# A change to a kernel

A Trainium2 kernel in raw Bass. Each change is traced through the code before it is run; then its result is given, and at the end why.

## The inputs

From the reference program:

~~~python
kernel_name = 'mk_adj_seq_d1_adj_r2_2232e3'
_drawn_inputs = setup_inputs
def setup_inputs(seed: int=0):
    np.random.seed(seed)
    _w = jnp.asarray
    def _rec_inputs():
        import jax
        import jax.numpy as jnp
        _gk = jax.random.key(seed)
        x = -0.0005207 + 1.001 * jax.random.normal(jax.random.fold_in(_gk, 1), (64, 128, 256), jnp.float32)
        _a = jax.random.bernoulli(jax.random.fold_in(_gk, 2), 0.0625, (64, 128, 128))
        _a = jnp.logical_or(_a, jnp.swapaxes(_a, -1, -2))
        _a = jnp.logical_or(_a, jnp.eye(128, dtype=bool))
        adj = _a.astype(jnp.int32)
        return (x, adj)
    x, adj = _rec_inputs()
    def _L0_gnn_setup():
        import jax, jax.numpy as jnp
        import numpy as np
        B, S, D, H = (2, 1024, 256, 8)
        HD = D // H
        EPS = 1e-05
        def _ln(x, g, b):
            mu = jnp.mean(x, axis=-1, keepdims=True)
            var = jnp.mean((x - mu) ** 2, axis=-1, keepdims=True)
            return (x - mu) * jax.lax.rsqrt(var + EPS) * g + b
        key = jax.random.key(seed)
        ks = jax.random.split(key, 16)
        x = jax.random.normal(ks[0], (B, S, D), dtype=jnp.float32)
        adj = jax.random.randint(ks[1], (B, S, S), 0, 2, dtype=jnp.int32)
        adj = adj.at[:, jnp.arange(S), jnp.arange(S)].set(1)
        edge_attr = jax.random.normal(ks[2], (B, S, S), dtype=jnp.float32)
        sc = 1.0 / np.sqrt(D)
        p = lambda k, shp: jax.random.normal(k, shp, dtype=jnp.float32) * sc
        return {'x': x, 'adj_matrix': adj, 'edge_attr_matrix': edge_attr, 'ln1_g': jnp.ones((D,)), 'ln1_b': jnp.zeros((D,)), 'ln2_g': jnp.ones((D,)), 'ln2_b': jnp.zeros((D,)), 'wq': p(ks[3], (D, D)), 'bq': jnp.zeros((D,)), 'wk': p(ks[4], (D, D)), 'bk': jnp.zeros((D,)), 'wv': p(ks[5], (D, D)), 'bv': jnp.zeros((D,)), 'wo': p(ks[6], (D, D)), 'bo': jnp.zeros((D,)), 'w1': p(ks[7], (D, 4 * D)), 'b1': jnp.zeros((4 * D,)), 'w2': p(ks[8], (4 * D, D)), 'b2': jnp.zeros((D,))}
    _L0_gnn_all = _L0_gnn_setup()
    _L0_gnn_in = {k: v for k, v in _L0_gnn_all.items() if k in ('ln1_g', 'ln1_b', 'ln2_g', 'ln2_b', 'wq', 'bq', 'wk', 'bk', 'wv', 'bv', 'wo', 'bo', 'w1', 'b1', 'w2', 'b2')}
    del _L0_gnn_all
    return {'x': x, 'adj': adj, 'L0_gnn_ln1_g': _L0_gnn_in['ln1_g'], 'L0_gnn_ln1_b': _L0_gnn_in['ln1_b'], 'L0_gnn_ln2_g': _L0_gnn_in['ln2_g'], 'L0_gnn_ln2_b': _L0_gnn_in['ln2_b'], 'L0_gnn_wq': _L0_gnn_in['wq'], 'L0_gnn_bq': _L0_gnn_in['bq'], 'L0_gnn_wk': _L0_gnn_in['wk'], 'L0_gnn_bk': _L0_gnn_in['bk'], 'L0_gnn_wv': _L0_gnn_in['wv'], 'L0_gnn_bv': _L0_gnn_in['bv'], 'L0_gnn_wo': _L0_gnn_in['wo'], 'L0_gnn_bo': _L0_gnn_in['bo'], 'L0_gnn_w1': _L0_gnn_in['w1'], 'L0_gnn_b1': _L0_gnn_in['b1'], 'L0_gnn_w2': _L0_gnn_in['w2'], 'L0_gnn_b2': _L0_gnn_in['b2']}
def setup_inputs(seed=0):
    import zlib
    import numpy as np
    out = dict(_drawn_inputs(seed))
    spreads = {'L0_gnn_ln1_g': (1.0, 0.2),
     'L0_gnn_ln1_b': (0.0, 0.1),
     'L0_gnn_ln2_g': (1.0, 0.2),
     'L0_gnn_ln2_b': (0.0, 0.1),
     'L0_gnn_bq': (0.0, 0.267),
     'L0_gnn_bk': (0.0, 0.8),
     'L0_gnn_bv': (0.0, 0.1),
     'L0_gnn_bo': (0.0, 0.1),
     'L0_gnn_b1': (0.0, 0.1),
     'L0_gnn_b2': (0.0, 0.1)}
    factors = {}
    for name, (base, spread) in spreads.items():
        noise = np.random.default_rng([zlib.crc32(name.encode()), seed]).standard_normal(out[name].shape)
        drawn = base * np.exp(spread * noise) if base else spread * noise
        out[name] = jnp.asarray(drawn.astype(out[name].dtype))
    for name, factor in factors.items():
        out[name] = (out[name] * factor).astype(out[name].dtype)
    return out
~~~

## The kernel

This version passes the check below. Parts that the changes do not touch are left out, as marked.

~~~python
from contextlib import ExitStack
import concourse.bass as bass
from concourse import mybir
ALU = mybir.AluOpType
ACT = mybir.ActivationFunctionType
F32 = mybir.dt.float32
F32R = mybir.dt.float32r
I32 = mybir.dt.int32
P = 128
D = 256
DC = D // P
NH = 8
HD = D // NH
HC = P // HD
FF = 4 * D
FC = FF // P
GG = 4
T = GG * P
HB = 4
EPS = 1e-5
SCALE = float(HD) ** -0.5
MASKED = 1e30
UNIT = 8
def gnn_layer(nc, x, adj, ln1_g, ln1_b, ln2_g, ln2_b, wq, bq, wk, bk, wv, bv, wo, bo, w1, b1, w2, b2, out):
    NG = x.shape[0] // GG
# ... lines 26 to 28 left out
    ROWS = T // UNIT
    with ExitStack() as ctx:
        def sb(name, shape, dt=F32):
            return ctx.enter_context(nc.sbuf_tensor(name, shape, dt))
        def sem(name):
            return ctx.enter_context(nc.semaphore(name))
        raw = {n: sb(f"{n}_raw", [P, s[0], s[1]]) for n, s in
               dict(wq=(DC, D), wk=(DC, D), wv=(DC, D), wo=(DC, D), w1=(DC, FF), w2=(FC, D)).items()}
        hi = {n: sb(f"{n}_hi", list(t.shape), F32R) for n, t in raw.items()}
        lo = {n: sb(f"{n}_lo", list(t.shape), F32R) for n, t in raw.items()}
        ln_cols = sb("ln_cols", [P, 4, DC])
        bias_in = sb("bias_in", [P, 3 * DC + FC])
        bias_col = sb("bias_col", [P, 3 * DC + FC])
        bq_scaled = sb("bq_scaled", [P, DC])
        bo_row = sb("bo_row", [P, D])
# ... lines 44 to 84 left out
        att = ctx.enter_context(nc.psum_tensor("att", [P, 4, 512], F32))
        step = ctx.enter_context(nc.psum_tensor("step", [P, 2, 512], F32))
        mlp = ctx.enter_context(nc.psum_tensor("mlp", [P, 2, 512], F32))
# ... lines 88 to 90 left out
        p_ident, p_const = sem("p_ident"), sem("p_const")
        a_whi, d_wlo = sem("a_whi"), sem("d_wlo")
        s_bcol, d_bcol, s_bo, d_bo = sem("s_bcol"), sem("d_bcol"), sem("s_bo"), sem("d_bo")
# ... lines 94 to 106 left out
        PER = UNIT // GG
        HALF = UNIT // DC
        def wait(eng, semaphore, value):
            if not isinstance(value, int) or value > 0:
                eng.wait_ge(semaphore, value)
        def split_product(psum, w, n_from, n_to, a_hi, a_lo, k, first, last, skip=False):
            for t, (l, r) in enumerate(((lo[w], a_hi), (hi[w], a_lo), (hi[w], a_hi))):
                mm = nc.tensor.matmul(psum, l[:, k, n_from:n_to], r, start=first and t == 0, stop=last and t == 2)
            return mm
        def split_product_rows(psum, a_hi, a_lo, w, k, first, last, skip=False):
            for t, (l, r) in enumerate(((a_hi, lo[w]), (a_lo, hi[w]), (a_hi, hi[w]))):
                mm = nc.tensor.matmul(psum, l, r[:, k, :], start=first and t == 0, stop=last and t == 2,
                                      skip_group_check=skip)
            return mm
        block = ctx.enter_context(nc.Block())
        FIRST, LAST = 3, NG - 2
        def pipeline(eng, body):
            for i in range(FIRST):
                body(UNIT * i, lambda k: 0 <= i + k < NG)
            with eng.Fori(UNIT * FIRST, UNIT * LAST + 1, UNIT) as base:
                body(base, lambda k: True)
            for i in range(LAST + 1, NG + 2):
                body(UNIT * i, lambda k: 0 <= i + k < NG)
        @block.sync
        def _(sp):
            def load_x(g):
                sp.dma_start(x_in[:, :, :], xs[bass.ds(g * ROWS, T), :].rearrange("(j p) d -> p j d", p=P)).then_inc(dma_x, 16)
            def load_adj(g):
                sp.dma_start(adj_in[:, :, :], adjs[bass.ds(g * ROWS, T), :].rearrange("(j p) d -> p j d", p=P)).then_inc(dma_adj, 16)
            load_x(0)
            with nc.allow_non_contiguous_dma(reason="vectors onto partitions, once"):
                for n, vec in enumerate((ln1_g, ln1_b, ln2_g, ln2_b)):
                    sp.dma_start(ln_cols[:, n, :], vec.rearrange("(k p) -> p k", p=P)).then_inc(dma_small, 16)
                for n, vec in enumerate((bq, bk, bv, b1)):
                    k = vec.shape[0] // P
                    sp.dma_start(bias_in[:, DC * n:DC * n + k], vec.rearrange("(k p) -> p k", p=P)).then_inc(dma_small, 16)
            for dst, vec in ((bo_row, bo), (b2_row, b2)):
                sp.dma_start(dst[:, :], vec.rearrange("(a d) -> a d", a=1).to_broadcast([P, D])).then_inc(dma_small, 16)
            for n, w in (("wq", wq), ("wk", wk), ("wv", wv)):
                sp.dma_start(raw[n][:, :, :], w.rearrange("(k p) n -> p k n", p=P)).then_inc(dma_qkv, 16)
            load_adj(0)
            for n, w in (("wo", wo), ("w1", w1), ("w2", w2)):
                sp.dma_start(raw[n][:, :, :], w.rearrange("(k p) n -> p k n", p=P)).then_inc(dma_rest, 16)
            def body(base, has):
                if has(1):
                    sp.wait_ge(d_nx, base + UNIT)
                    sp.wait_ge(p_xbo, base + UNIT)
                    sp.sem_inc(sp_alone, 1)
                    load_x(base + UNIT)
                    sp.wait_ge(d_bias, base + UNIT)
                    sp.sem_inc(sp_alone, 1)
                    load_adj(base + UNIT)
                if has(-2):
                    sp.wait_ge(d_y, base - UNIT)
                    sp.sem_inc(sp_alone, 1)
                    sp.dma_start(outs[bass.ds((base - 2 * UNIT) * ROWS, T), :].rearrange("(j p) d -> p j d", p=P),
                                 y[:, :, :]).then_inc(dma_out, 16)
            pipeline(sp, body)
            sp.wait_ge(dma_out, 16 * NG)
        @block.gpsimd
        def _(pool):
            pool.memset(ident[:, :], 0.0).then_inc(p_const, 1)
            pool.memset(eps_t[:, :], EPS).then_inc(p_const, 1)
            pool.memset(mhalf[:, :], -0.5).then_inc(p_const, 1)
            pool.wait_ge(p_const, 3)
            pool.affine_select(out=ident[:, :], in_=ident[:, :], compare_op=ALU.not_equal, fill=1.0, base=0,
                               pattern=[[-1, P]], channel_multiplier=1).then_inc(p_ident, 1)
            def rstd(mv, ve, rs, js, d_mv, p_ve, p_rs, at, inc):
                j0, j1 = js
                pool.wait_ge(d_mv, at)
                pool.tensor_tensor(ve[:, j0:j1], mv[:, j0:j1, 1], eps_t[:, j0:j1], ALU.add).then_inc(p_ve, inc)
                pool.wait_ge(p_ve, at)
                pool.tensor_tensor(rs[:, j0:j1], ve[:, j0:j1], mhalf[:, j0:j1], ALU.pow).then_inc(p_rs, inc)
            def add_bo(ga, j):
                wait(pool, d_x1, ga - UNIT + PER * (j + 1))
                pool.wait_ge(dma_x, 2 * ga + 16)
                pool.tensor_tensor(x_bo[:, j, :], x_in[:, j, :], bo_row[:, :], ALU.add).then_inc(p_xbo, PER)
            def add_b2(g, j):
                pool.wait_ge(d_x1, g + PER * (j + 1))
                wait(pool, d_y, g - UNIT)
                pool.sem_inc(p_alone, 1)
                pool.tensor_tensor(x1_b2[:, bass.ds(((g // UNIT) % 2) * (GG * D) + j * D, D)], x1[:, j, :],
                                   b2_row[:, :], ALU.add).then_inc(p_x1b2, PER)
            def scale_prob(g, j):
                pool.wait_ge(d_rinv, g + PER * (j + 1))
                for half in range(2):
                    heads = slice(4 * half, 4 * half + 4)
                    pool.tensor_tensor(prob[:, j % 2, heads, :], prob[:, j % 2, heads, :],
                                       rinv[:, heads].unsqueeze(2).to_broadcast([P, 4, P]), ALU.mult).then_inc(p_prob, 1)
            def rstd2(g, j):
                rstd(mv2, ve2, rs2, (j, j + 1), d_mv2, p_ve2, p_rs2, g + PER * (j + 1), PER)
            rstd(mv1, ve1, rs1, (0, GG), d_mv1, p_ve1, p_rs1, UNIT, UNIT)
            pool.wait_ge(d_bo, 1)
            for j in range(GG):
                add_bo(0, j)
            def body(base, has):
                if has(0):
                    scale_prob(base, 0)
                if has(-1):
                    rstd2(base - UNIT, 3)
                    if has(0):
                        add_bo(base, 3)
                    add_b2(base - UNIT, 3)
                if has(0):
                    scale_prob(base, 1)
                    rstd2(base, 0)
                if has(1):
                    rstd(mv1, ve1, rs1, (0, GG), d_mv1, p_ve1, p_rs1, base + 2 * UNIT, UNIT)
                    add_bo(base + UNIT, 0)
                if has(0):
                    scale_prob(base, 2)
                    rstd2(base, 1)
                    add_b2(base, 0)
                    add_b2(base, 1)
                if has(1):
                    add_bo(base + UNIT, 1)
                if has(0):
                    scale_prob(base, 3)
                    rstd2(base, 2)
                    add_b2(base, 2)
                if has(1):
                    add_bo(base + UNIT, 2)
            pipeline(pool, body)
        @block.tensor
        def _(pe):
            pe.wait_ge(dma_small, 160)
            pe.wait_ge(dma_qkv, 48)
            pe.wait_ge(dma_rest, 48)
            col = 0
            for n, ln_b, chunks in (("wq", 1, DC), ("wk", 1, DC), ("wv", 1, DC), ("w1", 3, FC)):
                for m in range(chunks):
                    for k in range(DC):
                        mm = nc.tensor.matmul(att[:, 0, col:col + 1], raw[n][:, k, m * P:(m + 1) * P],
                                              ln_cols[:, ln_b, k:k + 1], start=(k == 0), stop=(k == DC - 1))
                    col += 1
            mm.then_inc(s_bcol, 1)
            pe.wait_ge(d_bcol, 1)
            for k in range(DC):
                mm = nc.tensor.matmul(att[:, 1, 0:D], bias_col[:, 2 * DC + k:2 * DC + k + 1].to_broadcast([P, P]),
                                      raw["wo"][:, k, :], start=(k == 0), stop=(k == DC - 1))
            mm.then_inc(s_bo, 1)
            pe.wait_ge(p_ident, 1)
            def nx_transpose(ga, k, freed=None):
                if freed is not None:
                    pe.wait_ge(a_h, freed)
                if k == 0:
                    pe.wait_ge(d_nx, ga + UNIT)
                for j in range(GG):
                    mm = nc.tensor.transpose(step[:, k, j * P:(j + 1) * P], nx[:, j, k * P:(k + 1) * P], ident[:, :])
                mm.then_inc(s_nxT, HALF)
            def project_qk(ga, m):
                if m == 0:
                    pe.wait_ge(d_nxT, ga + UNIT)
                if m >= 2:
                    pe.wait_ge(a_qk, ga + PER * (m - 1))
                w, c0 = ("wq", "wk")[m % 2], (m // 2) * P
                for k in range(DC):
                    mm = split_product(step[:, m % 2, :], w, c0, c0 + P, nxT_hi[:, k, :], nxT_lo[:, k, :], k,
                                       k == 0, k == DC - 1)
                mm.then_inc(s_qk, PER)
            def project_v(g, j):
                to = att[:, 3 if j == 3 else 2, D:2 * D]
                for k in range(DC):
                    mm = split_product_rows(to, nxT_hi[:, k, j * P:(j + 1) * P],
                                            nxT_lo[:, k, j * P:(j + 1) * P], "wv", k, k == 0, k == DC - 1)
                mm.then_inc(s_v, PER)
            def scores(g, j):
                wait(pe, d_oTlo, g + PER * (j - 1))
                for hh in (0, 1, 3, 4, 5, 7, 2, 6):
                    if j == 0 and hh in (0, 4):
                        pe.wait_ge(a_qk, g + 2 * PER * (hh // HC + 1))
                    if hh == 2:
                        wait(pe, d_x1, g + PER * (j - 1))
                    r0 = (hh % HC) * HD
                    mm = nc.tensor.matmul(att[:, hh % 4, (hh // 4) * P:(hh // 4 + 1) * P],
                                          qT[r0:r0 + HD, hh // HC, j * P:(j + 1) * P],
                                          kT[r0:r0 + HD, hh // HC, j * P:(j + 1) * P], start=True, stop=True,
                                          tile_position=(r0, 0))
                mm.then_inc(s_score, PER)
            def prob_transpose(g, j, others):
                if others is not None:
                    pe.wait_ge(d_score, others)
                else:
                    pe.wait_ge(d_x1, g + PER * j)
                for half in range(2):
                    pe.wait_ge(p_prob, g + PER * j + half + 1)
                    for i in range(4):
                        mm = nc.tensor.transpose(att[:, half, i * P:(i + 1) * P], prob[:, j % 2, 4 * half + i, :],
                                                 ident[:, :])
                    mm.then_inc(s_probT, 1)
            def weigh_values(g, j):
                if j == 1:
                    pe.wait_ge(d_v, g + 3 * PER)
                else:
                    pe.wait_ge(d_v, g + (PER if j == 0 else UNIT))
                pe.wait_ge(d_probT, g + PER * (j + 1))
                for hh in range(NH):
                    p0 = (hh % HC) * HD
                    mm = nc.tensor.matmul(att[p0:p0 + HD, 3, (hh // HC) * P:(hh // HC + 1) * P],
                                          v[:, j, hh * HD:(hh + 1) * HD], probT[:, hh, :], start=True, stop=True,
                                          tile_position=(0, p0))
                mm.then_inc(s_oT, PER)
            def project_out(g, j, v_read):
                if v_read is not None:
                    pe.wait_ge(d_v, v_read)
                pe.wait_ge(d_oTlo, g + PER * (j + 1))
                for k in range(DC):
                    mm = split_product_rows(att[:, 2, D:2 * D], oT_hi[:, k, :], oT_lo[:, k, :], "wo", k,
                                            k == 0, k == DC - 1)
                mm.then_inc(s_proj, PER)
            def n2_transpose(gc, k, freed):
                if freed is not None:
                    pe.wait_ge(a_h, freed)
                if k == 0:
                    pe.wait_ge(d_n2, gc + UNIT)
                for j in range(GG):
                    mm = nc.tensor.transpose(step[:, k, j * P:(j + 1) * P], n2[:, j, k * P:(k + 1) * P], ident[:, :])
                mm.then_inc(s_n2T, HALF)
            def mlp_up(gc, c, projected=None):
                if c == 0:
                    pe.wait_ge(d_n2T, gc + UNIT)
                if projected is not None:
                    pe.wait_ge(a_qk, projected)
                elif c >= 2:
                    pe.wait_ge(a_h, gc + c - 1)
                for k in range(DC):
                    mm = split_product(step[:, c % 2, :], "w1", c * P, (c + 1) * P, n2T_hi[:, k, :], n2T_lo[:, k, :], k,
                                       k == 0, k == DC - 1)
                mm.then_inc(s_up, 1)
            def mlp_down(gc, c):
                if c == 0:
                    wait(pe, d_y, gc)
                pe.wait_ge(d_hlo, gc + c + 1)
                for j in range(GG):
                    mm = split_product_rows(mlp[:, j // 2, (j % 2) * D:(j % 2 + 1) * D],
                                            h_hi[:, c % HB, j * P:(j + 1) * P], h_lo[:, c % HB, j * P:(j + 1) * P],
                                            "w2", c, c == 0 and j % 2 == 0, c == FC - 1, skip=True)
                mm.then_inc(s_down, 1)
            pe.wait_ge(d_wlo, 3)
            for k in range(DC):
                nx_transpose(0, k)
            for m in range(2 * DC):
                project_qk(0, m)
            pe.wait_ge(d_wlo, 6)
            pe.wait_ge(d_bo, 1)
            def body(base, has):
                before, ahead, two_ago = base - UNIT, base + UNIT, base - 2 * UNIT
                def after_scores(j):
                    return base + PER * (j + 1) if has(0) else None
                if has(0):
                    scores(base, 0)
                if has(-2):
                    mlp_up(two_ago, 5, base + UNIT if has(0) else None)
                    mlp_up(two_ago, 6)
                if has(-1):
                    prob_transpose(before, 3, after_scores(0))
                if has(-2):
                    mlp_down(two_ago, 3)
                if has(-1):
                    weigh_values(before, 3)
                if has(0):
                    if not has(-1):
                        pe.wait_ge(d_score, base + PER)
                    project_v(base, 0)
                if has(-2):
                    mlp_down(two_ago, 4)
                if has(-1):
                    project_out(before, 3, base + PER if has(0) else None)
                if has(-2):
                    mlp_up(two_ago, 7)
                if has(0):
                    if not has(-1):
                        pe.wait_ge(d_v, base + PER)
                    scores(base, 1)
                if has(-2):
                    mlp_down(two_ago, 5)
                if has(-1):
                    for k in range(DC):
                        n2_transpose(before, k, base - 2 * UNIT + 7 + k if has(-2) else None)
                if has(0):
                    prob_transpose(base, 0, after_scores(1))
                if has(-2):
                    mlp_down(two_ago, 6)
                if has(0):
                    weigh_values(base, 0)
                    project_v(base, 1)
                if has(-2):
                    mlp_down(two_ago, 7)
                if has(0):
                    project_out(base, 0, base + 2 * PER)
                if has(-1):
                    mlp_up(before, 0)
                    mlp_up(before, 1)
                if has(0):
                    scores(base, 2)
                if has(-1):
                    mlp_up(before, 2)
                    mlp_up(before, 3)
                if has(0):
                    prob_transpose(base, 1, after_scores(2))
                    project_v(base, 3)
                if has(-1):
                    mlp_down(before, 0)
                if has(0):
                    weigh_values(base, 1)
                    project_v(base, 2)
                if has(-1):
                    mlp_down(before, 1)
                if has(1):
                    nx_transpose(ahead, 0, before + 3 if has(-1) else None)
                    nx_transpose(ahead, 1, before + 4 if has(-1) else None)
                if has(0):
                    project_out(base, 1, base + UNIT)
# ... lines 420 to 433 left out
                if has(0):
                    project_out(base, 2, None)
                if has(-1):
                    mlp_up(before, 4, ahead + 3 * PER if has(1) else None)
            pipeline(pe, body)
        @block.scalar
        def _(act):
            act.wait_ge(dma_small, 160)
            act.wait_ge(dma_qkv, 48)
            for n in ("wq", "wk", "wv"):
                for k in range(DC):
                    w = act.activation(hi[n][:, k, :], raw[n][:, k, :], ACT.Identity, scale=ln_cols[:, 0, k:k + 1])
                w.then_inc(a_whi, 1)
            act.wait_ge(dma_rest, 48)
            act.copy(hi["wo"][:, :, :], raw["wo"][:, :, :]).then_inc(a_whi, 1)
            for k in range(DC):
                w = act.activation(hi["w1"][:, k, :], raw["w1"][:, k, :], ACT.Identity, scale=ln_cols[:, 2, k:k + 1])
            w.then_inc(a_whi, 1)
            act.copy(hi["w2"][:, :, :], raw["w2"][:, :, :]).then_inc(a_whi, 1)
            def nxT_high(ga, k):
                act.wait_ge(s_nxT, ga + HALF * (k + 1))
                act.copy(nxT_hi[:, k, :], step[:, k, :]).then_inc(a_nxT, HALF)
            def qk_out(ga, m):
                act.wait_ge(s_qk, ga + PER * (m + 1))
                c = m // 2
                if m % 2 == 0:
                    i = act.activation(qT[:, c, :], step[:, 0, :], ACT.Identity, bias=bq_scaled[:, c:c + 1], scale=SCALE)
                else:
                    i = act.activation(kT[:, c, :], step[:, 1, :], ACT.Identity, bias=bias_col[:, DC + c:DC + c + 1])
                i.then_inc(a_qk, PER)
            def n2T_high(gc, k):
                act.wait_ge(s_n2T, gc + HALF * (k + 1))
                act.copy(n2T_hi[:, k, :], step[:, k, :]).then_inc(a_n2T, HALF)
            def gelu(gc, c):
                act.wait_ge(s_up, gc + c + 1)
                if c >= 2:
                    act.wait_ge(d_hlo, gc + c - 1)
                act.activation(h[:, c % 2, :], step[:, c % 2, :], ACT.Gelu,
                               bias=bias_col[:, 3 * DC + c:3 * DC + c + 1]).then_inc(a_h, 1)
            def softmax(g, j):
                for half in range(2):
                    act.wait_ge(d_score, g + PER * j + half + 1)
                    for hh in range(4 * half, 4 * half + 4):
                        i = act.activation(prob[:, j % 2, hh, :], sneg[:, hh, :], ACT.Exp, bias=mneg[:, hh:hh + 1],
                                           scale=-1.0, accum_out=lsum[:, hh:hh + 1])
                    i.then_inc(a_prob, 1)
            def oT_high(g, j):
                act.wait_ge(s_oT, g + PER * (j + 1))
                act.copy(oT_hi[:, :, :], att[:, 3, 0:D].rearrange("p (c q) -> p c q", c=DC)).then_inc(a_oThi, PER)
            act.wait_ge(d_bcol, 2)
            for k in range(DC):
                nxT_high(0, k)
            for m in range(2 * DC):
                qk_out(0, m)
            def body(base, has):
                before, ahead, two_ago = base - UNIT, base + UNIT, base - 2 * UNIT
                if has(0):
                    softmax(base, 0)
                if has(-2):
                    gelu(two_ago, 5)
                if has(-1):
                    oT_high(before, 3)
                if has(-2):
                    gelu(two_ago, 6)
                    gelu(two_ago, 7)
                if has(0):
                    softmax(base, 1)
                if has(-1):
                    n2T_high(before, 0)
                    n2T_high(before, 1)
                if has(0):
                    oT_high(base, 0)
                if has(-1):
                    gelu(before, 0)
                    gelu(before, 1)
                if has(0):
                    softmax(base, 2)
                if has(-1):
                    gelu(before, 2)
                if has(0):
                    oT_high(base, 1)
                if has(-1):
                    gelu(before, 3)
                if has(1):
                    nxT_high(ahead, 0)
                    nxT_high(ahead, 1)
                if has(0):
                    softmax(base, 3)
                if has(1):
                    qk_out(ahead, 0)
                    qk_out(ahead, 1)
                if has(0):
                    oT_high(base, 2)
                if has(1):
                    qk_out(ahead, 2)
                    qk_out(ahead, 3)
                if has(-1):
                    gelu(before, 4)
            pipeline(act, body)
        @block.vector
        def _(dve):
            def low(out_, full, high):
                return dve.tensor_tensor(out_, full, high.bitcast(F32), ALU.subtract)
            def ln_stats(src, st, mv, js, d_st, d_mv, at, inc):
                for j in js:
                    i = dve.bn_stats(st[:, j, :], src[:, j, :])
                i.then_inc(d_st, inc)
                dve.wait_ge(d_st, at)
                dve.sem_inc(d_alone, 1)
                for j in js:
                    i = dve.bn_aggr(mv[:, j, :], st[:, j, :])
                i.then_inc(d_mv, inc)
            def ln1_stats(ga, half):
                dve.wait_ge(dma_x, 2 * ga + 16)
                ln_stats(x_in, st1, mv1, (2 * half, 2 * half + 1), d_st1, d_mv1, ga + HALF * (half + 1), HALF)
            def ln1_apply(ga):
                dve.wait_ge(p_rs1, ga + UNIT)
                for j in range(GG):
                    i = dve.tensor_scalar(nx[:, j, :], x_in[:, j, :], mv1[:, j, 0:1], rs1[:, j:j + 1],
                                          ALU.subtract, ALU.mult)
                i.then_inc(d_nx, UNIT)
            def nxT_low(ga, k):
                dve.wait_ge(a_nxT, ga + HALF * (k + 1))
                low(nxT_lo[:, k, :], step[:, k, :], nxT_hi[:, k, :]).then_inc(d_nxT, HALF)
            def v_out(g, j):
                dve.wait_ge(s_v, g + PER * ((0, 1, 3, 2)[j] + 1))
                dve.tensor_copy(v[:, j, :], att[:, 3 if j == 3 else 2, D:2 * D]).then_inc(d_v, PER)
            def edges(ga):
                dve.wait_ge(dma_adj, 2 * ga + 16)
                dve.tensor_scalar(adj_m[:, :, :], adj_in[:, :, :], 0.0, 1.0, ALU.is_gt, ALU.subtract).then_inc(d_adj, HALF)
                dve.scalar_tensor_tensor(out=adj_e[:, :, :], in0=adj_in[:, :, :], scalar=0.1, in1=adj_in[:, :, :],
                                         op0=ALU.mult, op1=ALU.mult).then_inc(d_adj, HALF)
                dve.wait_ge(d_adj, ga + UNIT)
                dve.scalar_tensor_tensor(out=edge_bias[:, :, :], in0=adj_m[:, :, :], scalar=MASKED, in1=adj_e[:, :, :],
                                         op0=ALU.mult, op1=ALU.add).then_inc(d_bias, UNIT)
            def score_max(g, j, half):
                if j == 0 and half == 0:
                    dve.wait_ge(d_bias, g + UNIT)
                dve.wait_ge(s_score, g + PER * (j + 1))
                dve.sem_inc(d_alone, 1)
                for hh in range(4 * half, 4 * half + 4):
                    i = dve.tensor_tensor_reduce(out=sneg[:, hh, :], in0=att[:, hh % 4, (hh // 4) * P:(hh // 4 + 1) * P],
                                                 in1=edge_bias[:, j, :], scale=-1.0, scalar=3e38, op0=ALU.add,
                                                 op1=ALU.min, accum_out=mneg[:, hh:hh + 1])
                i.then_inc(d_score, 1)
            def sums_inverse(g, j):
                dve.wait_ge(a_prob, g + PER * (j + 1))
                dve.reciprocal(rinv[:, :], lsum[:, :]).then_inc(d_rinv, PER)
            def probT_out(g, j):
                for half in range(2):
                    dve.wait_ge(s_probT, g + PER * j + half + 1)
                    dve.tensor_copy(probT[:, 4 * half:4 * half + 4, :],
                                    att[:, half, :].rearrange("p (h q) -> p h q", h=4)).then_inc(d_probT, 1)
            def oT_low(g, j):
                dve.wait_ge(a_oThi, g + PER * (j + 1))
                low(oT_lo[:, :, :], att[:, 3, 0:D].rearrange("p (c q) -> p c q", c=DC), oT_hi[:, :, :]).then_inc(d_oTlo, PER)
            def residual(g, j):
                dve.wait_ge(p_xbo, g + PER * (j + 1))
                wait(dve, p_x1b2, g - UNIT + PER * (j + 1))
                dve.wait_ge(s_proj, g + PER * (j + 1))
                dve.tensor_tensor(x1[:, j, :], att[:, 2, D:2 * D], x_bo[:, j, :], ALU.add).then_inc(d_x1, PER)
            def ln2_stats(g, j):
                dve.wait_ge(d_x1, g + PER * (j + 1))
                ln_stats(x1, st2, mv2, (j,), d_st2, d_mv2, g + PER * (j + 1), PER)
            def ln2_apply(g, j):
                dve.wait_ge(p_rs2, g + PER * (j + 1))
                dve.tensor_scalar(n2[:, j, :], x1[:, j, :], mv2[:, j, 0:1], rs2[:, j:j + 1], ALU.subtract,
                                  ALU.mult).then_inc(d_n2, PER)
            def n2T_low(gc, k):
                dve.wait_ge(a_n2T, gc + HALF * (k + 1))
                low(n2T_lo[:, k, :], step[:, k, :], n2T_hi[:, k, :]).then_inc(d_n2T, HALF)
            def h_split(gc, c):
                dve.wait_ge(a_h, gc + c + 1)
                if c >= HB:
                    dve.wait_ge(s_down, gc + c - HB + 1)
                dve.tensor_copy(h_hi[:, c % HB, :], h[:, c % 2, :]).then_inc(d_hhi, 1)
                dve.wait_ge(d_hhi, gc + c + 1)
                low(h_lo[:, c % HB, :], h[:, c % 2, :], h_hi[:, c % HB, :]).then_inc(d_hlo, 1)
            def y_out(gc, half):
                dve.wait_ge(s_down, gc + UNIT)
                if half == 0:
                    dve.wait_ge(p_x1b2, gc + UNIT)
                    wait(dve, dma_out, 2 * gc)
                resid = x1_b2[:, bass.ds(((gc // UNIT) % 2) * (GG * D) + half * 2 * D, 2 * D)]
                dve.tensor_tensor(y[:, 2 * half:2 * half + 2, :], mlp[:, half, :].rearrange("p (j d) -> p j d", j=2),
                                  resid.rearrange("p (j d) -> p j d", j=2), ALU.add).then_inc(d_y, HALF)
            ln1_stats(0, 0)
            ln1_stats(0, 1)
            dve.wait_ge(dma_small, 160)
            for m, n in enumerate(("wq", "wk", "wv")):
                dve.wait_ge(a_whi, m + 1)
                for k in range(DC):
                    i = dve.scalar_tensor_tensor(out=lo[n][:, k, :], in0=raw[n][:, k, :], scalar=ln_cols[:, 0, k:k + 1],
                                                 in1=hi[n][:, k, :].bitcast(F32), op0=ALU.mult, op1=ALU.subtract)
                i.then_inc(d_wlo, 1)
            ln1_apply(0)
            dve.wait_ge(s_bcol, 1)
            dve.tensor_tensor(bias_col[:, :], att[:, 0, 0:3 * DC + FC], bias_in[:, :], ALU.add).then_inc(d_bcol, 1)
            dve.wait_ge(d_bcol, 1)
            dve.tensor_scalar(bq_scaled[:, :], bias_col[:, 0:DC], SCALE, None, ALU.mult).then_inc(d_bcol, 1)
            dve.wait_ge(s_bo, 1)
            dve.tensor_tensor(bo_row[:, :], att[:, 1, 0:D], bo_row[:, :], ALU.add).then_inc(d_bo, 1)
            for k in range(DC):
                nxT_low(0, k)
            edges(0)
            dve.wait_ge(a_whi, 4)
            low(lo["wo"][:, :, :], raw["wo"][:, :, :], hi["wo"][:, :, :]).then_inc(d_wlo, 1)
            dve.wait_ge(a_whi, 6)
            for k in range(DC):
                i = dve.scalar_tensor_tensor(out=lo["w1"][:, k, :], in0=raw["w1"][:, k, :], scalar=ln_cols[:, 2, k:k + 1],
                                             in1=hi["w1"][:, k, :].bitcast(F32), op0=ALU.mult, op1=ALU.subtract)
            i.then_inc(d_wlo, 1)
            low(lo["w2"][:, :, :], raw["w2"][:, :, :], hi["w2"][:, :, :]).then_inc(d_wlo, 1)
            def body(base, has):
                before, ahead, two_ago = base - UNIT, base + UNIT, base - 2 * UNIT
                if has(0):
                    score_max(base, 0, 0)
                    score_max(base, 0, 1)
                if has(-2):
                    h_split(two_ago, 4)
                if has(-1):
                    probT_out(before, 3)
                if has(0):
                    sums_inverse(base, 0)
                if has(0):
                    v_out(base, 0)
                if has(-1):
                    oT_low(before, 3)
                if has(-2):
                    h_split(two_ago, 5)
                if has(-1):
                    residual(before, 3)
                    ln2_stats(before, 3)
                if has(-2):
# ... lines 668 to 710 left out
                if has(0):
                    oT_low(base, 1)
                    v_out(base, 2)
                if has(1):
                    nxT_low(ahead, 0)
                if has(0):
                    residual(base, 1)
                if has(1):
                    nxT_low(ahead, 1)
                if has(0):
                    ln2_stats(base, 1)
                if has(0):
                    score_max(base, 3, 0)
                    score_max(base, 3, 1)
                    ln2_apply(base, 1)
                if has(-1):
                    h_split(before, 2)
                if has(0):
                    probT_out(base, 2)
                    sums_inverse(base, 3)
                    oT_low(base, 2)
# ... lines 732 to 741 left out
_INS = ['x', 'adj'] + ['L0_gnn_' + n for n in ('ln1_g', 'ln1_b', 'ln2_g', 'ln2_b', 'wq', 'bq', 'wk', 'bk', 'wv', 'bv',
                                              'wo', 'bo', 'w1', 'b1', 'w2', 'b2')]
_OUTS = [((64, 128, 256), 'float32')]
def kernel(**inputs):
# ... lines 746 to 751 left out
    for name in _INS:
        a = _np.ascontiguousarray(inputs[name])
        arrays[f"in_{name}_dram"] = a
        args.append(nc.dram_tensor(f"in_{name}_dram", a.shape, _mybir.dt.from_np(a.dtype), kind="ExternalInput").ap())
    for i, (shape, dtype) in enumerate(_OUTS):
        dt = _mybir.dt.from_np(_np.dtype(dtype))
        args.append(nc.dram_tensor(f"out_{i}_dram", shape, dt, kind="ExternalOutput").ap())
# ... lines 759 to 763 left out
~~~

## The check

Each version is built for the chip and then run in the instruction-level simulator with its race detector on. The run must end, and the outputs must be finite and agree with the reference within bounds. A version can fail by a data race, a semaphore race, a deadlock, NaN or inf, wrong values, a read of memory that it has not written, or a refusal by the build. The simulator fills memory that was never written with NaN and refuses most reads of bytes that still belong to an earlier tile.

## Change 1, to the kernel above

~~~diff
--- before.py
+++ after.py
@@ -142,11 +142,7 @@
                     sp.dma_start(bias_in[:, DC * n:DC * n + k], vec.rearrange("(k p) -> p k", p=P)).then_inc(dma_small, 16)
             for dst, vec in ((bo_row, bo), (b2_row, b2)):
                 sp.dma_start(dst[:, :], vec.rearrange("(a d) -> a d", a=1).to_broadcast([P, D])).then_inc(dma_small, 16)
-            for n, w in (("wq", wq), ("wk", wk), ("wv", wv)):
-                sp.dma_start(raw[n][:, :, :], w.rearrange("(k p) n -> p k n", p=P)).then_inc(dma_qkv, 16)
             load_adj(0)
-            for n, w in (("wo", wo), ("w1", w1), ("w2", w2)):
-                sp.dma_start(raw[n][:, :, :], w.rearrange("(k p) n -> p k n", p=P)).then_inc(dma_rest, 16)
             def body(base, has):
                 if has(1):
                     sp.wait_ge(d_nx, base + UNIT)
@@ -196,12 +192,13 @@
             def rstd2(g, j):
                 rstd(mv2, ve2, rs2, (j, j + 1), d_mv2, p_ve2, p_rs2, g + PER * (j + 1), PER)
             rstd(mv1, ve1, rs1, (0, GG), d_mv1, p_ve1, p_rs1, UNIT, UNIT)
-            pool.wait_ge(d_bo, 1)
-            for j in range(GG):
-                add_bo(0, j)
             def body(base, has):
                 if has(0):
                     scale_prob(base, 0)
+                if not has(-1):
+                    pool.wait_ge(d_bo, 1)
+                    for j in range(GG):
+                        add_bo(0, j)
                 if has(-1):
                     rstd2(base - UNIT, 3)
                     if has(0):
@@ -229,23 +226,14 @@
             pipeline(pool, body)
         @block.tensor
         def _(pe):
-            pe.wait_ge(dma_small, 160)
-            pe.wait_ge(dma_qkv, 48)
-            pe.wait_ge(dma_rest, 48)
-            col = 0
-            for n, ln_b, chunks in (("wq", 1, DC), ("wk", 1, DC), ("wv", 1, DC), ("w1", 3, FC)):
-                for m in range(chunks):
-                    for k in range(DC):
-                        mm = nc.tensor.matmul(att[:, 0, col:col + 1], raw[n][:, k, m * P:(m + 1) * P],
-                                              ln_cols[:, ln_b, k:k + 1], start=(k == 0), stop=(k == DC - 1))
-                    col += 1
-            mm.then_inc(s_bcol, 1)
-            pe.wait_ge(d_bcol, 1)
-            for k in range(DC):
-                mm = nc.tensor.matmul(att[:, 1, 0:D], bias_col[:, 2 * DC + k:2 * DC + k + 1].to_broadcast([P, P]),
-                                      raw["wo"][:, k, :], start=(k == 0), stop=(k == DC - 1))
-            mm.then_inc(s_bo, 1)
-            pe.wait_ge(p_ident, 1)
+            def bias_behind(weights, col):
+                for n, ln_b, chunks in weights:
+                    for m in range(chunks):
+                        for k in range(DC):
+                            mm = nc.tensor.matmul(mlp[:, 0, col:col + 1], raw[n][:, k, m * P:(m + 1) * P],
+                                                  ln_cols[:, ln_b, k:k + 1], start=(k == 0), stop=(k == DC - 1))
+                        col += 1
+                mm.then_inc(s_bcol, 1)
             def nx_transpose(ga, k, freed=None):
                 if freed is not None:
                     pe.wait_ge(a_h, freed)
@@ -342,19 +330,33 @@
                                             h_hi[:, c % HB, j * P:(j + 1) * P], h_lo[:, c % HB, j * P:(j + 1) * P],
                                             "w2", c, c == 0 and j % 2 == 0, c == FC - 1, skip=True)
                 mm.then_inc(s_down, 1)
-            pe.wait_ge(d_wlo, 3)
+            pe.wait_ge(p_ident, 1)
             for k in range(DC):
                 nx_transpose(0, k)
+            pe.wait_ge(dma_small, 160)
+            pe.wait_ge(dma_qkv, 48)
+            bias_behind((("wq", 1, DC), ("wk", 1, DC), ("wv", 1, DC)), 0)
             for m in range(2 * DC):
+                if m < 2:
+                    pe.wait_ge(d_wlo, m + 1)
                 project_qk(0, m)
-            pe.wait_ge(d_wlo, 6)
-            pe.wait_ge(d_bo, 1)
+            def setup_rest():
+                pe.wait_ge(dma_rest, 48)
+                pe.wait_ge(d_bcol, 2)
+                for k in range(DC):
+                    mm = nc.tensor.matmul(mlp[:, 1, 0:D], bias_col[:, 2 * DC + k:2 * DC + k + 1].to_broadcast([P, P]),
+                                          raw["wo"][:, k, :], start=(k == 0), stop=(k == DC - 1))
+                mm.then_inc(s_bo, 1)
+                bias_behind((("w1", 3, FC),), 3 * DC)
             def body(base, has):
                 before, ahead, two_ago = base - UNIT, base + UNIT, base - 2 * UNIT
                 def after_scores(j):
                     return base + PER * (j + 1) if has(0) else None
                 if has(0):
                     scores(base, 0)
+                if not has(-1):
+                    setup_rest()
+                    pe.wait_ge(d_wlo, 3)
                 if has(-2):
                     mlp_up(two_ago, 5, base + UNIT if has(0) else None)
                     mlp_up(two_ago, 6)
@@ -393,8 +395,12 @@
                 if has(-2):
                     mlp_down(two_ago, 7)
                 if has(0):
+                    if not has(-1):
+                        pe.wait_ge(d_wlo, 4)
                     project_out(base, 0, base + 2 * PER)
                 if has(-1):
+                    if not has(-2):
+                        pe.wait_ge(d_wlo, 5)
                     mlp_up(before, 0)
                     mlp_up(before, 1)
                 if has(0):
@@ -406,6 +412,8 @@
                     prob_transpose(base, 1, after_scores(2))
                     project_v(base, 3)
                 if has(-1):
+                    if not has(-2):
+                        pe.wait_ge(d_wlo, 6)
                     mlp_down(before, 0)
                 if has(0):
                     weigh_values(base, 1)
@@ -438,18 +446,17 @@
             pipeline(pe, body)
         @block.scalar
         def _(act):
-            act.wait_ge(dma_small, 160)
-            act.wait_ge(dma_qkv, 48)
-            for n in ("wq", "wk", "wv"):
-                for k in range(DC):
-                    w = act.activation(hi[n][:, k, :], raw[n][:, k, :], ACT.Identity, scale=ln_cols[:, 0, k:k + 1])
+            for n, w in (("wq", wq), ("wk", wk), ("wv", wv)):
+                act.dma_start(raw[n][:, :, :], w.rearrange("(k p) n -> p k n", p=P)).then_inc(dma_qkv, 16)
+            for n, w in (("wo", wo), ("w1", w1), ("w2", w2)):
+                act.dma_start(raw[n][:, :, :], w.rearrange("(k p) n -> p k n", p=P)).then_inc(dma_rest, 16)
+            def weight_high(n, gain):
+                if gain is None:
+                    w = act.copy(hi[n][:, :, :], raw[n][:, :, :])
+                else:
+                    for k in range(DC):
+                        w = act.activation(hi[n][:, k, :], raw[n][:, k, :], ACT.Identity, scale=ln_cols[:, gain, k:k + 1])
                 w.then_inc(a_whi, 1)
-            act.wait_ge(dma_rest, 48)
-            act.copy(hi["wo"][:, :, :], raw["wo"][:, :, :]).then_inc(a_whi, 1)
-            for k in range(DC):
-                w = act.activation(hi["w1"][:, k, :], raw["w1"][:, k, :], ACT.Identity, scale=ln_cols[:, 2, k:k + 1])
-            w.then_inc(a_whi, 1)
-            act.copy(hi["w2"][:, :, :], raw["w2"][:, :, :]).then_inc(a_whi, 1)
             def nxT_high(ga, k):
                 act.wait_ge(s_nxT, ga + HALF * (k + 1))
                 act.copy(nxT_hi[:, k, :], step[:, k, :]).then_inc(a_nxT, HALF)
@@ -480,15 +487,25 @@
             def oT_high(g, j):
                 act.wait_ge(s_oT, g + PER * (j + 1))
                 act.copy(oT_hi[:, :, :], att[:, 3, 0:D].rearrange("p (c q) -> p c q", c=DC)).then_inc(a_oThi, PER)
-            act.wait_ge(d_bcol, 2)
+            act.wait_ge(dma_small, 160)
+            act.wait_ge(dma_qkv, 48)
+            weight_high("wq", 0)
             for k in range(DC):
                 nxT_high(0, k)
+            weight_high("wk", 0)
+            weight_high("wv", 0)
+            act.wait_ge(d_bcol, 2)
             for m in range(2 * DC):
                 qk_out(0, m)
+            act.wait_ge(dma_rest, 48)
+            weight_high("wo", None)
             def body(base, has):
                 before, ahead, two_ago = base - UNIT, base + UNIT, base - 2 * UNIT
                 if has(0):
                     softmax(base, 0)
+                if not has(-1):
+                    weight_high("w1", 2)
+                    act.wait_ge(d_bcol, 3)
                 if has(-2):
                     gelu(two_ago, 5)
                 if has(-1):
@@ -498,6 +515,8 @@
                     gelu(two_ago, 7)
                 if has(0):
                     softmax(base, 1)
+                if not has(-1):
+                    weight_high("w2", None)
                 if has(-1):
                     n2T_high(before, 0)
                     n2T_high(before, 1)
@@ -617,47 +636,52 @@
                 resid = x1_b2[:, bass.ds(((gc // UNIT) % 2) * (GG * D) + half * 2 * D, 2 * D)]
                 dve.tensor_tensor(y[:, 2 * half:2 * half + 2, :], mlp[:, half, :].rearrange("p (j d) -> p j d", j=2),
                                   resid.rearrange("p (j d) -> p j d", j=2), ALU.add).then_inc(d_y, HALF)
+            def weight_low(n, nth, gain):
+                dve.wait_ge(a_whi, nth)
+                if gain is None:
+                    i = low(lo[n][:, :, :], raw[n][:, :, :], hi[n][:, :, :])
+                else:
+                    for k in range(DC):
+                        i = dve.scalar_tensor_tensor(out=lo[n][:, k, :], in0=raw[n][:, k, :],
+                                                     scalar=ln_cols[:, gain, k:k + 1], in1=hi[n][:, k, :].bitcast(F32),
+                                                     op0=ALU.mult, op1=ALU.subtract)
+                i.then_inc(d_wlo, 1)
             ln1_stats(0, 0)
             ln1_stats(0, 1)
+            ln1_apply(0)
             dve.wait_ge(dma_small, 160)
-            for m, n in enumerate(("wq", "wk", "wv")):
-                dve.wait_ge(a_whi, m + 1)
-                for k in range(DC):
-                    i = dve.scalar_tensor_tensor(out=lo[n][:, k, :], in0=raw[n][:, k, :], scalar=ln_cols[:, 0, k:k + 1],
-                                                 in1=hi[n][:, k, :].bitcast(F32), op0=ALU.mult, op1=ALU.subtract)
-                i.then_inc(d_wlo, 1)
-            ln1_apply(0)
+            weight_low("wq", 1, 0)
+            for k in range(DC):
+                nxT_low(0, k)
             dve.wait_ge(s_bcol, 1)
-            dve.tensor_tensor(bias_col[:, :], att[:, 0, 0:3 * DC + FC], bias_in[:, :], ALU.add).then_inc(d_bcol, 1)
+            dve.tensor_tensor(bias_col[:, 0:3 * DC], mlp[:, 0, 0:3 * DC], bias_in[:, 0:3 * DC], ALU.add).then_inc(d_bcol, 1)
+            weight_low("wk", 2, 0)
             dve.wait_ge(d_bcol, 1)
             dve.tensor_scalar(bq_scaled[:, :], bias_col[:, 0:DC], SCALE, None, ALU.mult).then_inc(d_bcol, 1)
-            dve.wait_ge(s_bo, 1)
-            dve.tensor_tensor(bo_row[:, :], att[:, 1, 0:D], bo_row[:, :], ALU.add).then_inc(d_bo, 1)
-            for k in range(DC):
-                nxT_low(0, k)
+            weight_low("wv", 3, 0)
             edges(0)
-            dve.wait_ge(a_whi, 4)
-            low(lo["wo"][:, :, :], raw["wo"][:, :, :], hi["wo"][:, :, :]).then_inc(d_wlo, 1)
-            dve.wait_ge(a_whi, 6)
-            for k in range(DC):
-                i = dve.scalar_tensor_tensor(out=lo["w1"][:, k, :], in0=raw["w1"][:, k, :], scalar=ln_cols[:, 2, k:k + 1],
-                                             in1=hi["w1"][:, k, :].bitcast(F32), op0=ALU.mult, op1=ALU.subtract)
-            i.then_inc(d_wlo, 1)
-            low(lo["w2"][:, :, :], raw["w2"][:, :, :], hi["w2"][:, :, :]).then_inc(d_wlo, 1)
             def body(base, has):
                 before, ahead, two_ago = base - UNIT, base + UNIT, base - 2 * UNIT
                 if has(0):
                     score_max(base, 0, 0)
                     score_max(base, 0, 1)
+                if not has(-1):
+                    dve.wait_ge(s_bo, 1)
+                    dve.tensor_tensor(bo_row[:, :], mlp[:, 1, 0:D], bo_row[:, :], ALU.add).then_inc(d_bo, 1)
+                    dve.wait_ge(s_bcol, 2)
+                    dve.tensor_tensor(bias_col[:, 3 * DC:], mlp[:, 0, 3 * DC:3 * DC + FC], bias_in[:, 3 * DC:],
+                                      ALU.add).then_inc(d_bcol, 1)
+                    weight_low("wo", 4, None)
+                    v_out(base, 0)
                 if has(-2):
                     h_split(two_ago, 4)
                 if has(-1):
                     probT_out(before, 3)
                 if has(0):
                     sums_inverse(base, 0)
-                if has(0):
-                    v_out(base, 0)
-                if has(-1):
+                if has(-1):
+                    if has(0):
+                        v_out(base, 0)
                     oT_low(before, 3)
                 if has(-2):
                     h_split(two_ago, 5)
@@ -719,9 +743,13 @@
                     nxT_low(ahead, 1)
                 if has(0):
                     ln2_stats(base, 1)
+                if not has(-1):
+                    weight_low("w1", 5, 2)
                 if has(0):
                     score_max(base, 3, 0)
                     score_max(base, 3, 1)
+                if not has(-1):
+                    weight_low("w2", 6, None)
                     ln2_apply(base, 1)
                 if has(-1):
                     h_split(before, 2)
~~~

### Trace

1. The diff, in order.
- sync: the six weight loads leave this queue; `load_adj(0)` stays.
- gpsimd: `wait_ge(d_bo, 1)` and the four `add_bo(0, j)` move into the first body, after `scale_prob(base, 0)`.
- tensor prologue: the bias products move from `att` banks 0 and 1 to `mlp` banks 0 and 1, and `s_bcol` now gets two increments. `nx_transpose(0, k)` comes first, and `setup_rest` runs after `scores(0, 0)`.
- tensor body: first-use waits on `d_wlo` 3, 4, 5 and 6.
- scalar: it issues the weight DMAs, and `weight_high` is spread over the prologue and first body.
- vector: `weight_low` is spread out, `bias_col` is written in two parts (`d_bcol` reaches 3), and `bo_row` and `v_out(0, 0)` move into the first body.
- last vector hunk: `if not has(-1):` is inserted between `score_max(base, 3, 1)` and `ln2_apply(base, 1)`.

2. Weight DMAs on scalar. The three `dma_qkv` increments total 48 and the three `dma_rest` total 48. PE waits each total before reading the `raw` weights it covers, and scalar waits `dma_small` 160 and `dma_qkv` 48 before `weight_high("wq", 0)`. `dma_rest` 48 is waited before `weight_high("wo", None)`, which precedes w1 and w2. Vector reads `raw` only after `a_whi` 1 to 6, incremented in the order wq, wk, wv, wo, w1, w2, matching `nth`. The Trainium skill's DMA page says only the full 16 per transfer means the data landed; the full totals are what is waited.

3. Can the prologue stall on itself? Vector does the statistics, and pool's `rstd` answers. `ln1_apply(0)` raises `d_nx` to 8, so PE transposes into `step`. Scalar makes the high half of wq, then `nxT_high`. Vector's `weight_low("wq", 1, 0)` gives `d_wlo` 1 and then `d_nxT` 8. PE's first `bias_behind` needs only DMAs and gives `s_bcol` 1. Vector makes `d_bcol` 1, `d_wlo` 2, `d_bcol` 2, `d_wlo` 3. PE projection m=0 waits `d_wlo` 1 and m=1 waits 2; m=2 and 3 use `a_qk`. Scalar's `qk_out` needs `d_bcol` 2, and vector's steps up to it need nothing from `qk_out`. No cycle.

4. Do the biases in `mlp` collide? The first vector read covers columns 0:6 of bank 0. `setup_rest` waits `d_bcol` 2, which follows that read, before writing bank 1 and then columns 6:14 of bank 0. Vector reads bank 1 after `s_bo` 1 and bank 0 after `s_bcol` 2. While vector reads bank 1, PE writes bank 0: different banks. The first `mlp_down(0, 0)` comes behind `d_wlo` 6, later than both reads on vector's stream. Its `start` at c=0 begins a fresh group. Who writes `bias_col` before its readers? Columns 0:6 before `d_bcol` 1, columns 6:14 before `d_bcol` 3; `gelu` of group 0 runs after scalar's wait for 3. Closed.

5. First body, base 0. PE issues `scores(0, 0)` and the `setup_rest` products, then waits `d_wlo` 3 and `d_score` 2 and issues `project_v(0, 0)`. Vector does both halves of `score_max`, then `bo_row` (`d_bo` 1), the second bias part, `weight_low("wo", 4, None)` and `v_out(0, 0)` on `s_v` 2. None of vector's waits ahead of `v_out` needs PE beyond `setup_rest`. Scalar has `softmax(0, 0)` before w1, giving `a_prob` 2; vector's `sums_inverse` then frees pool's `scale_prob(0, 0)`. Pool next sees `d_bo` 1 and fills four `x_bo` slots, raising `p_xbo` to 8. The residual needs those, and nothing earlier in `scale_prob(0, 0)` needs a residual. Closed.

6. Later weight waits. `d_wlo` 4 is made before `v_out(0, 0)`; 5 by `weight_low("w1", 5, 2)` near the end of vector's first body; 6 by w2 after `score_max(0, 3, 1)`. PE asks for 5 and 6 in the body at base 8, after group-0 work those vector steps depend on. Scalar issues w2's high half after `softmax(0, 1)`. `v_out` under `has(-1)` and `has(0)` still runs for each base from 8 on, once per group. These counts hold.

7. The last vector hunk. Before the change `ln2_apply(base, 1)` belonged to `if has(0):`. It is now the second statement of `if not has(-1):`. Is `has(-1)` false on more than one trip? `lambda k: 0 <= i + k < NG` at i=0 gives -1, so false there. At i=1 and 2 it gives 0 and 1, so true. In `Fori` the lambda is always true. With 64/4 = 16 groups the tail starts at i=15, where `has(-1)` is 14, true; at i=16 it is 15, true. At i=17 `has(-1)` tests 16 < 16 through `LAST + 1 .. NG + 1`, and 16 is indeed false there.

8. Correction of the i=17 count: `i + k` is 17 - 1 = 16, so `not has(-1)` is also true at i=17, if the tail reaches it. It ends at NG + 1 = 17, so the first-body blocks would be emitted once more at base 136. That is a late concern: pool would repeat `add_bo(0, j)`, and PE would repeat `setup_rest` with its waits long met. It matters only if i=17 is reached.

9. Count `d_n2`. `ln2_apply` adds PER = 2. Group 0 (i=0) gets j=1, and with the other three makes 8, so `n2_transpose(0, 0)` at i=1, waiting for `gc + UNIT` = 8, passes. Group 1 (base 8, i=1) skips j=1, so its other three calls bring `d_n2` to 14. At i=2 PE reaches `n2_transpose(8, 0)` and `pe.wait_ge(d_n2, gc + UNIT)` asks for 16.

10. Could group 2's `ln2_apply(16, 0)` supply the missing 2? It needs `p_rs2` 18, hence `d_x1` 18 from `residual(16, 0)`, which waits `s_proj` 18. That is raised by `project_out(16, 0)`, which PE issues after `n2_transpose(before, k)` in the same body. PE's own stream is blocked ahead of it, so 14 stays below 16. Vector lines 668 to 710 and 732 to 741 are left out, but the diff adds no call there, and the printed j=1 call was the one for each group.

11. Is anything met sooner? Steps 3 to 6 leave the prologue and the bodies at base 0 and 8 ordered. The stall comes in the unrolled body at base 16, on every schedule, before any tail trip. The tail repetition of step 8 is never reached. The forecast is that the run stops with PE waiting on `d_n2` and the other engines then starving behind it.

Verdict before the run: it deadlocks (chance of passing: 2 in 100).

### Result

The version deadlocked.

~~~text
DeadlockException: Deadlock detected!
simulate(): machine quiescent with 25 timeline(s) still parked — deadlock:
  core 0 I-1192: parked on SemWait { wait: SyncWait { sync_type: semaphore, id: 148, ant_name: Some("d_n2"), wait_mode: sem_ge_imm, wait_value: Some(16), wait_reg: None }, receive_overhead_ns: 29 }
  core 0 I-275: parked on SemWait { wait: SyncWait { sync_type: semaphore, id: 137, ant_name: Some("d_rinv"), wait_mode: sem_ge_imm, wait_value: Some(20), wait_reg: None }, receive_overhead_ns: 35 }
  core 0 I-2763: parked on SemWait { wait: SyncWait { sync_type: semaphore, id: 150, ant_name: Some("s_n2T"), wait_mode: sem_ge_imm, wait_value: Some(12), wait_reg: None }, receive_overhead_ns: 4 }
[cut]
~~~

## Trying a fix

Step 9 found it: PE is parked on `d_n2` 16. The cut message's `s_n2T` 12 is scalar's and `d_rinv` 20 pool's, both starved. `ln2_apply(base, 1)` must run under `has(0)`. Step 8's repeat at i=17 would then deadlock `v_out(136, 0)`, so first-trip blocks need `has(0)` too.

~~~diff
--- before.py
+++ after.py
@@ -196,5 +196,5 @@
                 if has(0):
                     scale_prob(base, 0)
-                if not has(-1):
+                if has(0) and not has(-1):
                     pool.wait_ge(d_bo, 1)
                     for j in range(GG):
@@ -355,5 +355,5 @@
                 if has(0):
                     scores(base, 0)
-                if not has(-1):
+                if has(0) and not has(-1):
                     setup_rest()
                     pe.wait_ge(d_wlo, 3)
@@ -504,5 +504,5 @@
                 if has(0):
                     softmax(base, 0)
-                if not has(-1):
+                if has(0) and not has(-1):
                     weight_high("w1", 2)
                     act.wait_ge(d_bcol, 3)
@@ -516,5 +516,5 @@
                 if has(0):
                     softmax(base, 1)
-                if not has(-1):
+                if has(0) and not has(-1):
                     weight_high("w2", None)
                 if has(-1):
@@ -666,5 +666,5 @@
                     score_max(base, 0, 0)
                     score_max(base, 0, 1)
-                if not has(-1):
+                if has(0) and not has(-1):
                     dve.wait_ge(s_bo, 1)
                     dve.tensor_tensor(bo_row[:, :], mlp[:, 1, 0:D], bo_row[:, :], ALU.add).then_inc(d_bo, 1)
@@ -744,11 +744,12 @@
                 if has(0):
                     ln2_stats(base, 1)
-                if not has(-1):
+                if has(0) and not has(-1):
                     weight_low("w1", 5, 2)
                 if has(0):
                     score_max(base, 3, 0)
                     score_max(base, 3, 1)
-                if not has(-1):
+                if has(0) and not has(-1):
                     weight_low("w2", 6, None)
+                if has(0):
                     ln2_apply(base, 1)
                 if has(-1):
~~~

Every group again adds 8 to `d_n2`, so PE's wait for 16 is met. With `has(0)` the set-up blocks run at i=0 only: at i=17 `setup_rest` no longer overwrites the last group's `mlp` sums, and no `v_out` waits for an `s_v` of 138. The remaining risk is a race in the moved `mlp` biases, but `d_bcol` 2 and `d_wlo` 6 order those reads before the later writes. Chance of passing: 90 in 100.

The patched version passed the check.

The pass confirms that the patch cures the stall; this version was not run on a chip. Nothing of the change is given up and no order is added. The `i=17` effects were never seen, since the stall came first; no run restored `ln2_apply(base, 1)` alone, so the need for the other `has(0)` guards rests on the code. The forecast's "Every group again adds 8 to `d_n2`" rests on left-out lines: only the j=1 `ln2_apply` is printed.

## Why change 1 failed

A wait needs increments that something issues: before the change `if has(0):` gave each group its own j=1 `ln2_apply`, and the inserted guard took that away from every group after group 0. The rule is arithmetic in the code. The Trainium skill's page on debugging hangs names unsatisfiable semaphore waits as a cause of hangs, so a chip would hang too (not run).

The trace in hindsight. The forecast was right. Steps 9 and 10 decided it. Step 9's "other three calls" rests on left-out lines, since only the j=1 call is printed; the parked wait fits it. Step 1 is wrong that `v_out(0, 0)` moves into the first body: it already ran there, and the change moves it ahead of `sums_inverse(base, 0)`.

Step 8 names the blocks emitted again at i=17, but stops short of their effect: 16 groups raise `s_v` to 128 only, so the vector queue would stall in `v_out(136, 0)` as well (not run). The patched version lacks this, because its guards read `has(0) and not has(-1)`.

To carry over. When a first-trip guard is inserted into a pipeline body, check which following statements it captures and recount their semaphore on the second group. Evaluate the guard on the drain trips too, where `not has(-1)` can be true again.
